# A change to a kernel

A Trainium2 kernel in raw Bass for eight cores. Each change is traced through the code before it is run; then its result is given, and at the end why.

## The inputs

From the reference program:

~~~python
kernel_name = 'mk_macaron_d2_jaxref_r4_1ac6cd'
~~~

The reference program's inputs, by name, type and shape, before any split over the cores:

~~~text
L0_attn_x: float32 [2, 2048, 256]
L0_attn_norm1_w: float32 [256]
L0_attn_norm2_w: float32 [256]
L0_attn_in_proj_w: float32 [1280, 256]
L0_attn_out_proj_w: float32 [256, 256]
L0_attn_fc_w: float32 [1024, 256]
L0_attn_proj_w: float32 [256, 1024]
L0_ffn_gamma: float32 [256]
L0_ffn_beta: float32 [256]
L0_ffn_w_q: float32 [2048, 256]
L0_ffn_keys: float32 [8, 64, 2, 128]
L0_ffn_key_in: float32 [4096, 256]
L0_ffn_key_out: float32 [4096, 256]
L1_attn_wq: float32 [16, 256, 16]
L1_attn_bq: float32 [16, 1, 16]
L1_attn_wk: float32 [16, 256, 16]
L1_attn_bk: float32 [16, 1, 16]
L1_attn_wv: float32 [16, 256, 16]
L1_attn_bv: float32 [16, 1, 16]
L1_attn_wo: float32 [256, 256]
L1_attn_bo: float32 [256]
L1_ffn_gate_W: float32 [256, 8]
L1_ffn_gate_b: float32 [8]
L1_ffn_expert_W: float32 [8, 256, 256]
L1_ffn_expert_b: float32 [8, 256]
~~~

## The kernel

This version passes the check below. Parts that the changes do not touch are left out, as marked.

~~~python
from contextlib import ExitStack
import numpy as np
import concourse.bass as bass
from concourse import mybir
F32 = mybir.dt.float32
F16 = mybir.dt.float16
BF16 = mybir.dt.bfloat16
U32 = mybir.dt.uint32
U16 = mybir.dt.uint16
ALU = mybir.AluOpType
ACT = mybir.ActivationFunctionType
AX_X = mybir.AxisListType.X
P = 128
D = 256
DH = D // P
LN_EPS = 1e-5
def wait_count(eng, sem, count):
    if count > 0:
        eng.wait_ge(sem, count)
# ... lines 20 to 34 left out
    def sb(self, name, shape, dt=F32):
        return self.stack.enter_context(self.nc.sbuf_tensor(f"{self.name}_{name}", shape, dt))
    def ps(self, name, shape, dt=F32):
        return self.stack.enter_context(self.nc.psum_tensor(f"{self.name}_{name}", shape, dt))
    def sem(self, name):
        self.sems.append(self.nc.alloc_semaphore(name=f"{self.name}_{name}"))
        return self.sems[-1]
# ... lines 42 to 53 left out
def row_statistics(c, st, NT, mean, rstd, var_eps=None, x=None, x_in=None):
# ... lines 55 to 61 left out
    def statistics(dve):
# ... lines 63 to 76 left out
        dve.scalar_tensor_tensor(out=w[1][:], in0=w[3][:], scalar=0.25, in1=w[2][:],
                                 op0=ALU.mult, op1=ALU.add).then_inc(var_ready, 1)
# ... lines 79 to 97 left out
def peer_ffn(nc, name, x, st, ident, ident16, NALL, NT, w, yT_dram, keys_dram, x_in=None):
    gamma, beta, w_q, keysT, key_inT, key_out = w
    H, K, NK, KD = 8, 8, 64, 128
    NE = NK * NK
    NJ = NE // P
    JG = 4
    NG = NJ // JG
    HK = H * K
    S = 2 * H * NK
    HM = P // 4
    NB = 4
    MQ = P // 2 // NB
    WS = 4096.0
    KS = 64.0
    PS = 16.0
    RING = 4
    LAG = 3
    LEAD = 4
    with Chip(nc, name) as c:
# ... lines 117 to 134 left out
        with Chip(nc, name + "a") as a:
# ... lines 136 to 139 left out
            RY = 4
# ... lines 141 to 185 left out
            with nc.Block() as block:
# ... lines 187 to 222 left out
                def _(dve):
                    statistics(dve)
                    def y_pair(i, k):
                        wait_count(dve, transposed, i - RY + 1)
                        for a in range(2):
                            t = 2 * i + a
                            ins = dve.tensor_scalar(y[:, i % RY, a, :], tile_of(x, t), mean[:, one(t)], rstd[:, one(t)],
                                                    ALU.subtract, ALU.mult)
                        ins.then_inc(y_ready, 1)
                    def stats_pair(i, k):
                        dve.wait_ge(yT_ready, i + 1)
                        for h in range(DH):
                            st = bst[:, h, i, :]
                            ins = dve.bn_stats(st, yT[:, i % RY, h, :, :].rearrange("p a n -> p (a n)"))
                        ins.then_inc(stats_done, 1)
# ... lines 238 to 250 left out
                    dve.tensor_scalar(rv[:], mv[:, :, 1], 1e-5, None, ALU.add).then_inc(var_ready, 1)
# ... lines 252 to 263 left out
                    dve.tensor_copy(xbias_wide[:], xbias[:].unsqueeze(2).broadcast_to([P, DH, P])).then_inc(affine_ready, 1)
# ... lines 265 to 307 left out
                def _(act):
# ... lines 309 to 324 left out
                    for n, pairs in enumerate(FOLDS):
                        pairs_of(act, FOLDS[n - 1] if n else 2, pairs, yT_pair)
                        act.wait_ge(folded, n + 1)
                        act.activation(wc[:, n // 2, (n % 2) * 512:(n % 2 + 1) * 512], psW[:, n % 2, :],
                                       ACT.Copy).then_inc(fold_copied, 1)
# ... lines 330 to 336 left out
                    for n in range(2):
                        act.wait_ge(shift_done, n + 1)
                        act.activation(shift_high[:, n * 512:(n + 1) * 512], psW[:, n, :], ACT.Copy, scale=KS)
                        act.activation(shift_wide[:, n * 512:(n + 1) * 512], psW[:, n, :], ACT.Copy, scale=KS
                                       ).then_inc(shift_copied, 1)
        with Chip(nc, name + "b") as b:
            sim = b.sb("sim", [P, S])
            top = b.sb("top", [P, 2 * H, K])
            topi = b.sb("topi", [P, 2 * H, K], U32)
            topf = b.sb("topf", [P, K, 2 * H], F16)
            pairs = b.sb("pairs", [P, H * K * K])
            pair = pairs[:].rearrange("p (h a b) -> p h a b", h=H, a=K)
            hot = pairs[:].bitcast(F16).rearrange("p (k n) -> p k n", k=K)
            best = b.sb("best", [P, K, H])
            pick = b.sb("pick", [P, K, H], U16)
            rank = b.sb("rank", [P, 2, HK], U16)
# ... lines 353 to 366 stand in the diff
            left = b.sb("left", [P, 2, HM, P], F16)
            right = b.sb("right", [P, 2, 2, HM, NJ], F16)
            A = b.sb("A", [P, 2, NJ, P])
            G = b.sb("G", [P, RING, JG * P])
            GP = b.sb("GP", [P, RING, 2, JG * P], F16)
            neg_ident = b.sb("neg_ident", [P, P], F16)
            BANKS = 3
            psO = b.ps("psO", [P, BANKS, 512])
# ... lines 375 to 377 left out
            psI = psS[:].bitcast(F16)
            sims_done, sim_copied, sim_used = (
                b.sem(n) for n in ("sims_done", "sim_copied", "sim_used"))
            expo_ready, ex_ready, cat_ready, cat_turned, catT_ready = (
                b.sem(n) for n in ("expo_ready", "ex_ready", "cat_ready", "cat_turned", "catT_ready"))
            factors_ready, built, A_ready = b.sem("factors_ready"), b.sem("built"), b.sem("A_ready")
# ... lines 384 to 389 stand in the diff
            out_high, out_low = b.sem("out_high"), b.sem("out_low")
            SPLITS = {(-LEAD, NG - 1): 4, (1 - LEAD, 0): 2, (1 - LEAD, 1): 2, (1 - LEAD, 2): 2,
                      (2 - LEAD, 0): 3, (2 - LEAD, 1): 3}
            assert sum(SPLITS.values()) == PIECES and JG * P == PIECE
            def splits(t, g):
                first = sum(n for at, n in SPLITS.items() if at < (t, g))
                return range(first, first + SPLITS.get((t, g), 0) if SPLIT_KEYS else first)
            def run(eng, step):
                for t in range(-LEAD, NT):
                    step(t, t // 2)
            def has(t):
# ... lines 401 to 406 stand in the diff
                @block.gpsimd
                def _(pool):
                    pool.iota(iota8[:], [[1, K], [0, 2 * HK]], base=0, channel_multiplier=0)
                    pool.iota(iota128[:], [[1, P]], base=0, channel_multiplier=0,
                              allow_small_or_imprecise_dtypes=True).then_inc(consts, 1)
                    def step(t, i, k=None):
                        for g in range(NG):
                            for i in splits(t, g):
                                pool.wait_ge(out_high, i + 1)
                                pool.tensor_tensor(piece_of(keyout, 1, i), G[:, i % RING, :], piece_of(keyout, 0, i),
                                                   ALU.subtract).then_inc(out_low, 1)
                    run(pool, step)
                @block.sync
                def _(sp):
                    def load_out_keys(i):
                        wait_count(sp, out_low, i - RING + 1)
                        src = key_out.rearrange("(c j) d -> c (j d)", j=NJ)
                        sp.dma_start(G[:, i % RING, :], src[:, i * PIECE:(i + 1) * PIECE]).then_inc(out_in[i % RING], 16)
                    def step(t, i, k=None):
                        k = t % 2 if k is None else k
                        u = t + LEAD
                        if has(u) and u >= LEAD:
                            wait_count(sp, o_done, NG * (u - RT + 1))
# ... lines 430 to 441 left out
                @block.tensor
                def _(pe):
                    PASSES = ((0, 0), (0, 1), (1, 0))
                    def experts(t, g, k, i):
                        if g == 0:
# ... lines 447 to 460 stand in the diff
                            pe.wait_ge(neg_ready, 1)
                        pe.wait_ge(high_ready, NG * t + g + 1)
# ... lines 463 to 469 stand in the diff
                            wait_count(pe, x_added, t - 1)
                        for j in range(JG):
                            jj = g * JG + j
                            for n, (gp, kp) in enumerate(PASSES):
                                mm = pe.matmul(psX[:, k, 0:D], GP[:, g % RING, gp, j * P:(j + 1) * P],
                                               keyout[:, kp, jj * D:(jj + 1) * D],
                                               start=(jj == 0 and n == 0), stop=(jj == NJ - 1 and n == 2))
                        mm.then_inc(prod_used, 1)
                    def build(u, q):
                        h = q // (NB // 2)
                        pe.wait_ge(factors_ready, 2 * u + h + 1)
                        wait_count(pe, A_ready, NB * u + q)
                        for n in range(MQ):
                            m = (q * MQ + n) % HM
                            for part in range(2):
                                for s in range(2):
                                    rows = slice(64 * s, 64 * s + 64)
# ... lines 487 to 499 left out
                    def turn(u):
                        pe.wait_ge(cat_ready, u + 1)
                        wait_count(pe, catT_ready, u)
                        wait_count(pe, sim_copied, 2 * min(u - 2 + LEAD, NT))
                        for n in range(NC):
                            mm = pe.transpose(psI[:, n * P:(n + 1) * P], cat[:, n, :, :].rearrange("p s n -> p (s n)"),
                                              ident16[:])
                        mm.then_inc(cat_turned, 1)
                    def step(t, i, k=None):
                        k = t % 2 if k is None else k
                        for g in range(NG):
# ... lines 511 to 513 left out
                                turn(t + 2)
                            if g % 2 == 1 and has(t + 1):
                                build(t + 1, g // 2)
                            if g >= LAG and has(t):
                                combine(t, g - LAG, k)
                            if g < LAG and has(t - 1):
# ... lines 520 to 526 stand in the diff
                    for g in range(NG - LAG, NG):
                        combine(NT - 1, g, 1)
                @block.scalar
                def _(act):
                    def split_high(t, g):
                        for i in splits(t, g):
                            act.wait_ge(out_in[i % RING], 16 * (i // RING + 1))
                            act.activation(piece_of(keyout, 0, i), G[:, i % RING, :], ACT.Copy, scale=KS)
                            act.activation(G[:, i % RING, :], G[:, i % RING, :], ACT.Copy, scale=KS).then_inc(out_high, 1)
                    def high(t, g):
                        act.wait_ge(prod_ready, NG * t + g + 1)
# ... lines 538 to 551 stand in the diff
                            if has(t):
                                act.wait_ge(o_done, NG * t + g + 1)
                                wait_count(act, prod_ready, NG * t + g - RING + 1)
                                act.activation(G[:, g % RING, :], bank(t, g), ACT.Gelu, scale=1 / KS
                                               ).then_inc(gelu_done, 1)
                            if has(before(t, g, 1)[0]):
                                high(*before(t, g, 1))
                            if g == 2 and has(t + 2):
                                v = t + 2
                                act.wait_ge(cat_turned, v + 1)
# ... lines 562 to 570 stand in the diff
                                turned = topf[:].rearrange("p k r -> p r k")
                                act.activation(turned[:, 0:H, :], topi[:, 0:H, :], ACT.Copy, scale=2.0)
                                act.activation(turned[:, H:2 * H, :], topi[:, H:2 * H, :], ACT.Copy).then_inc(topf_ready, 1)
                            if g % 2 == 1 and has(t + 1):
                                q = g // 2
                                act.wait_ge(built, NB * (t + 1) + q + 1)
                                wait_count(act, prod_ready, NG * t)
                                dst = A[:, 1 - k, :, :].rearrange("p j (s m) -> p s j m", s=2)[:, :, :, q * MQ:(q + 1) * MQ]
                                src = psA[:].rearrange("p s (m j) -> p s j m", j=NJ)
# ... lines 580 to 594 stand in the diff
                    flat = lambda ap: ap.rearrange("p h k -> p (h k)")
                    def product(t, g, k):
                        dve.wait_ge(gelu_done, NG * t + g + 1)
                        if g == 0:
                            dve.wait_ge(A_ready, NB * t + NB)
                        dve.tensor_tensor(bank(t, g), G[:, g % RING, :],
# ... lines 601 to 626 stand in the diff
                                if r % H == 0:
                                    dve.wait_ge(sim_copied, 2 * u + r // H + 1)
                                dve.max(top[:, r, :], sim[:, r * NK:(r + 1) * NK])
                        elif g == 1:
                            dve.drain()
                            for r in range(2 * H):
                                ins = dve.max_index(topi[:, r, :], top[:, r, :], sim[:, r * NK:(r + 1) * NK])
                            ins.then_inc(sim_used, 1)
                            dve.tensor_tensor(pair, top[:, 0:H, :].unsqueeze(3).broadcast_to([P, H, K, K]),
                                              top[:, H:2 * H, :].unsqueeze(2).broadcast_to([P, H, K, K]), ALU.add)
                        elif g == 2:
                            dve.drain()
                            for r in range(H):
                                dve.max(best[:, :, r], pair[:, r, :, :].rearrange("p a b -> p (a b)"))
                        elif g == 3:
                            dve.drain()
                            dve.tensor_tensor(expo[:], best[:], best[:, 0:1, :].broadcast_to([P, K, H]),
                                              ALU.subtract).then_inc(expo_ready, 1)
                            for r in range(H):
                                dve.max_index(pick[:, :, r], best[:, :, r], pair[:, r, :, :].rearrange("p a b -> p (a b)"))
                        elif g == 4:
# ... lines 648 to 651 left out
                            dve.tensor_tensor(hot, rank[:].rearrange("p a n -> p (a n)").unsqueeze(1).broadcast_to([P, K, 2 * HK]),
                                              iota8[:], ALU.is_equal)
                        elif g == 5:
                            dve.wait_ge(topf_ready, u + 1)
                            hv = hot.rearrange("p k (a r h) -> p (k a) r h", a=2, h=H)
                            of = topf[:].rearrange("p k (a h) -> p (k a) h", a=2).unsqueeze(2).broadcast_to([P, 2 * K, K, H])
                            dve.tensor_tensor(hv, hv, of, ALU.mult)
                        elif g == 6:
                            for width in (K // 2, K // 4):
                                dve.drain()
                                dve.tensor_tensor(hot[:, 0:width], hot[:, 0:width], hot[:, width:2 * width], ALU.add)
                            dve.drain()
                            dve.tensor_tensor(ixy[:].rearrange("p a n -> p (a n)"), hot[:, 0], hot[:, 1], ALU.add)
                            dve.drain()
                            dve.tensor_scalar(upper[:], ixy[:, 1, :], float(NJ), None, ALU.is_ge)
# ... lines 667 to 673 stand in the diff
                            dve.scalar_tensor_tensor(out=cat[:, 0, :, :], in0=twice(ixy[:, 1, :]), scalar=float(NJ),
                                                     in1=twice(ixy[:, 0, :]), op0=ALU.is_ge, op1=ALU.add)
# ... lines 676 to 690 stand in the diff
                        dve.scalar_tensor_tensor(out=xt, in0=psX[:, k, 0:D], scalar=0.5 / (PS * KS), in1=xt,
                                                 op0=ALU.mult, op1=ALU.add).then_inc(x_added, 1)
                    def row_stats(t):
                        dve.bn_stats(st[:, t, :], x[:, t, :])
                    def step(t, i, k=None):
                        k = t % 2 if k is None else k
# ... lines 697 to 708 stand in the diff
                                factors(t + 2, 0, g - 4, k)
                            if g == LAG + 2 and (has(t - 1) or has(t + 3)):
                                dve.drain()
                                if has(t - 1):
                                    row_stats(t - 1)
                            if has(t + 3):
# ... lines 715 to 718 left out
                    add_x(NT - 1, 1)
                    dve.drain()
                    row_stats(NT - 1)
def moe_ffn(nc, name, x, st, ident, NT, w, tokens=None, x_stored=None):
    gate_w, gate_b, expert_w, expert_b = w
    E, KTOP = 8, 2
    SCORE_EPS, W_MIN = 1e-4, 0.1
    KS = 512.0
# ... lines 727 to 730 left out
    with Chip(nc, name) as c:
# ... lines 732 to 745 left out
        ex = c.sb("ex", [P, GT, E])
        total = c.sb("total", [P, GT])
# ... lines 748 to 761 left out
        w_high, w_split, parts_ready = c.sem("w_high"), c.sem("w_split"), c.sem("parts_ready")
        gate_done, gate_copied = c.sem("gate_done"), c.sem("gate_copied")
        group_done = c.sem("group_done")
        logits_done, diff_ready, ex_ready, comb_ready = (
            c.sem(n) for n in ("logits_done", "diff_ready", "ex_ready", "comb_ready"))
# ... lines 767 to 772 left out
        def has(n):
            return 0 <= n < NGR
# ... lines 775 to 788 left out
        with nc.Block() as block:
            @block.gpsimd
            def _(pool):
                pool.iota(iota[:], [[1, E]], base=0, channel_multiplier=0).then_inc(consts, 1)
                def step(n, k):
                    for half in range(2 if has(n + 1) else 0):
                        pool.wait_ge(turn_copied, turns_before(n + 1) + half + 1)
                        tiles = slice(2 * half, 2 * half + 2)
                        pool.tensor_tensor(yTp[:, 1 - k, 1, tiles, :, :], yT[:, 1 - k, tiles, :, :],
                                           yTp[:, 1 - k, 0, tiles, :, :], ALU.subtract).then_inc(parts_ready, 1)
# ... lines 799 to 811 left out
            def _(pe):
# ... lines 813 to 849 left out
                def duo(n, u, k):
# ... lines 851 to 853 left out
                    if ep == 0:
                        pe.wait_ge(parts_ready, 2 * n + tp + 1)
# ... lines 856 to 879 left out
            def _(act):
# ... lines 881 to 892 left out
                def step(n, k):
# ... lines 894 to 896 left out
                    if n == -1:
                        act.wait_ge(w_in, 16 * (3 + DH))
                        for h in range(DH):
                            act.activation(ewp[:, 0, h, :], ew[:, h, :], ACT.Copy, scale=KS).then_inc(w_high, 1)
                    if has(n):
                        copy_comb(n)
                    if has(n + 1):
# ... lines 904 to 907 left out
                        act.activation(ex[:], diff[:], ACT.Exp).then_inc(ex_ready, 1)
                run(act, step)
            @block.vector
            def _(dve):
                statistics(dve)
                def normalise(n):
                    wait_count(dve, turned, turns_before(n - 1) + 2 if n > 0 else 0)
                    for a in range(GT):
                        t = GT * n + a
                        ins = dve.tensor_scalar(y[:, a, :], tile_of(x, t), mean[:, one(t)], rstd[:, one(t)],
                                                ALU.subtract, ALU.mult)
                    ins.then_inc(y_ready, 1)
# ... lines 920 to 927 left out
                def route_weights(n, k, piece):
                    wide = lambda ap: ap.unsqueeze(2).broadcast_to([P, GT, E])
                    if piece == 0:
                        dve.wait_ge(ex_ready, n + 1)
# ... lines 932 to 958 left out
                def combine(n, u, k):
                    ep, tp = u % (E // 2), u // (E // 2)
                    for q in range(2):
# ... lines 962 to 965 left out
                        for a in range(2):
                            ta = 2 * tp + a
                            xt = tile_of(x, GT * n + ta)
                            ins = dve.scalar_tensor_tensor(out=xt, in0=psY[:, u % 2, a, q * D:(q + 1) * D],
                                                           scalar=comb[:, k, ta, e:e + 1], in1=xt,
                                                           op0=ALU.mult, op1=ALU.add)
                    ins.then_inc(duo_used, 1)
                def add_bias(n, half):
# ... lines 974 to 977 left out
                    dve.tensor_tensor(xt, psB[:], xt, ALU.add).then_inc(bias_added, 1)
                dve.wait_ge(consts, 1)
                def step(n, k):
                    if n == -1:
                        normalise(0)
                        for h in range(DH):
                            dve.wait_ge(w_high, h + 1)
                            dve.scalar_tensor_tensor(out=ewp[:, 1, h, :], in0=ew[:, h, :], scalar=KS, in1=ewp[:, 0, h, :],
                                                     op0=ALU.mult, op1=ALU.subtract).then_inc(w_split, 1)
                        dve.tensor_scalar(eb[:], eb[:], KS, None, ALU.mult).then_inc(w_split, 1)
# ... lines 988 to 1013 left out
def recurrent_block(nc, name, x, st, ident, NT, SEQ, w):
    norm1, norm2, in_projT, out_projT, fcT, projT = w
    HD = 16
# ... lines 1017 to 1023 left out
    KS = 512.0
# ... lines 1025 to 1027 left out
    with Chip(nc, name) as c:
# ... lines 1029 to 1057 left out
        ms, root2, r2, r2t = (c.sb(n, [P, GT]) for n in ("ms", "root2", "r2", "r2t"))
# ... lines 1059 to 1062 left out
        PR = 3
# ... lines 1064 to 1083 left out
        def before(n, uses):
            return sum(uses(e) for e in range(-2, n))
# ... lines 1086 to 1109 left out
        with nc.Block() as block:
# ... lines 1111 to 1234 left out
            def _(act):
# ... lines 1236 to 1239 left out
                def copy_turned(dst, parts, base, half):
                    cols = slice(2 * half * P, 2 * (half + 1) * P)
                    src = psT[:].rearrange("p (h n) -> p h n", h=DH)
                    act.wait_ge(turned, base + half + 1)
                    act.activation(dst[:, :, cols], src, ACT.Copy)
                    act.activation(parts[:, 0, :, cols], src, ACT.Copy).then_inc(turn_copied, 1)
                def mean_square(n):
# ... lines 1247 to 1252 left out
                    act.activation(root2[:], ms[:], ACT.Sqrt, bias=r_eps[:], scale=1.0 / D).then_inc(root2_ready, 1)
                def hid_parts_high(n, m):
                    act.wait_ge(emptied, fc_base(n) + m + 1)
                    act.activation(hidp[:, 0, m, :], hid[:, m, :], ACT.Copy).then_inc(hid_high, 1)
# ... lines 1257 to 1261 left out
                def in_weights_high(hh):
                    act.wait_ge(w_scaled, hh + 1)
                    act.activation(wip[:, 0, hh, :], wi[:, hh, :], ACT.Copy, scale=KS).then_inc(w_high, 1)
                def step(n, k):
# ... lines 1266 to 1269 left out
                    if runs(n + 1):
                        wait_count(act, mixed_ready, n)
                        for m in range(TILES_P):
                            act.wait_ge(filled, proj_base(n) + m + 1)
                            dst = FIVE[1 - k][:, m // DH, m % DH, :]
                            src = psR[:, (proj_base(n) + m) % PR, :]
                            part = "qkvag"[m // DH]
                            if part in "qv":
                                ins = act.activation(dst, src, ACT.Copy, scale=1 / KS)
                            elif part == "k":
                                ins = act.activation(dst, src, ACT.Tanh, scale=1 / KS)
                            elif part == "a":
                                ins = act.activation(dst, src, ACT.Sigmoid, bias=two_bias[:], scale=1 / KS)
                            else:
                                ins = act.activation(dst, src, ACT.Sigmoid, scale=1 / KS)
                            ins.then_inc(emptied, 1)
# ... lines 1286 to 1296 left out
                    if runs(n - 1):
# ... lines 1298 to 1302 left out
                        for m in range(MF):
                            act.wait_ge(filled, fc_base(n) + m + 1)
                            act.activation(hid[:, m, :], psR[:, (fc_base(n) + m) % PR, :], ACT.Silu, scale=1 / KS).then_inc(emptied, 1)
# ... lines 1306 to 1308 left out
                    if n == -1:
                        act.wait_ge(w_scaled, DH + 1)
                        for w, parts in REST:
                            act.activation(parts[:, 0, :, :], w, ACT.Copy, scale=KS).then_inc(w_high, 1)
                run(act, step)
            @block.vector
            def _(dve):
# ... lines 1316 to 1321 left out
                dve.tensor_scalar(t1[:], t3[:], 1e-6, None, ALU.add).then_inc(sq1_ready, 1)
# ... lines 1323 to 1333 left out
                def in_weights_low(hh):
                    dve.wait_ge(w_high, hh + 1)
                    dve.scalar_tensor_tensor(out=wip[:, 1, hh, :], in0=wi[:, hh, :], scalar=KS, in1=wip[:, 0, hh, :],
                                             op0=ALU.mult, op1=ALU.subtract).then_inc(weights_ready, 1)
# ... lines 1338 to 1345 left out
                def normalise(n):
                    wait_count(dve, turned, turns_h1(n - 3) + 2 if n > 0 else 0)
                    for b in range(GT):
                        t = GT * n + b
                        ins = dve.tensor_scalar(y[:, b, :], tile_of(x, t), mean[:, one(t)], scale1[:, one(t)],
                                                ALU.subtract, ALU.mult)
                    ins.then_inc(y_ready, 1)
                def second_norm(n):
# ... lines 1354 to 1358 left out
                    for b in range(GT):
                        ins = dve.tensor_scalar(h2[:, b, :], x1[:, b, :], r2[:, b:b + 1], None, ALU.mult)
                    ins.then_inc(h2_ready, 1)
# ... lines 1362 to 1367 left out
                def recurrence(n, parity):
# ... lines 1369 to 1410 left out
                    dve.tensor_tensor(mixed[:], acc[:], v, ALU.add).then_inc(mixed_ready, 1)
                def finish(n):
# ... lines 1413 to 1415 left out
                    dve.scalar_tensor_tensor(out=xs, in0=psM[:].rearrange("p a n -> p (a n)"), scalar=RES / KS, in1=xs,
                                             op0=ALU.mult, op1=ALU.add).then_inc(mlp_added, 1)
                def first_residual(n):
# ... lines 1419 to 1425 left out
                    dve.scalar_tensor_tensor(out=x1f, in0=psX[:].rearrange("p a n -> p (a n)"), scalar=RES, in1=x1f,
                                             op0=ALU.mult, op1=ALU.add).then_inc(x1_ready, 1)
# ... lines 1428 to 1431 left out
                def split_rest(e):
                    w, parts = REST[e]
                    dve.wait_ge(w_high, DH + e + 1)
                    dve.scalar_tensor_tensor(out=parts[:, 1, :, :], in0=w, scalar=KS, in1=parts[:, 0, :, :],
                                             op0=ALU.mult, op1=ALU.subtract).then_inc(weights_ready, 1)
# ... lines 1437 to 1471 left out
def attention(nc, name, x, st, ident, identb, NB, NOWN, w, q_dram, k_dram, max_dram):
    wqk, bqk, wv, bv, woT, bo = w
    NH, HD = 16, 16
    NT = NB + NOWN
# ... lines 1476 to 1483 left out
    SCALE = float(1.0 / np.sqrt(HD))
    KB = 4
    ST = NOWN
    VC = 32
    GT = 4
    NG = NT // GT
# ... lines 1490 to 1492 left out
    with Chip(nc, name) as c:
        vaug = c.sb("vaug", [P, NH, NB, HD + 1])
        att = c.sb("att", [P, NH, ST, HD])
        with Chip(nc, name + "a") as a:
# ... lines 1497 to 1519 left out
            with nc.Block() as block:
# ... lines 1521 to 1524 left out
                def _(sp):
# ... lines 1526 to 1534 left out
                    for k in range(2):
                        sp.wait_ge(stored[k], 16 * 3 * DH * len(range(k, NG, 2)))
                @block.vector
                def _(dve):
                    statistics(dve)
                    def normalise(g):
                        wait_count(dve, turned, 2 * (g - 1))
                        for q in range(GT):
                            t = g * GT + q
                            ins = dve.tensor_scalar(y[:, g % 2, q, :], x[:, t, :], mean[:, one(t)], rstd[:, one(t)],
                                                    ALU.subtract, ALU.mult)
                        ins.then_inc(y_ready, 1)
                    def values(g):
                        wide = lambda ap: ap.rearrange("p (n e) -> p n e", n=NH)
                        dve.wait_ge(v_done, g + 1)
                        for t in range(GT):
                            ins = dve.tensor_tensor(vaug[:, :, GT * g + t, 0:HD],
                                                    wide(psV[:, t // 2, (t % 2) * D:(t % 2 + 1) * D]),
                                                    wide(bv_sb[:]), ALU.add)
                        ins.then_inc(v_copied, 1)
# ... lines 1555 to 1628 left out
        with Chip(nc, name + "b") as u_:
# ... lines 1630 to 1640 left out
            inv = u_.sb("inv", [P, ST])
# ... lines 1642 to 1663 left out
            with nc.Block() as block:
# ... lines 1665 to 1753 left out
                def _(act):
                    for n in steps:
                        for t in range(ST):
                            if runs(n):
                                wait_count(act, pv_done, ST * n + t - RP + 1)
                                for kb in range(KB):
                                    at = NB * n + KB * t + kb
                                    act.wait_ge(keys_done, at + 1)
                                    act.activation(pt[:, (ST * n + t) % RP, kb, :], psE[:, at % 3, :], ACT.Exp,
                                                   scale=SCALE).then_inc(exp_ready, 1)
                            if t == 1 and runs(n - 1):
                                act.wait_ge(pv_done, ST * n)
                                wait_count(act, o_turned, n - 1)
                                act.activation(oS[:], psO[:], ACT.Copy).then_inc(o_copied, 1)
                @block.vector
                def _(dve):
                    dve.wait_ge(consts, 1)
                    part_of = lambda j: mcat[:, j * ST:(j + 1) * ST]
                    def maxima(v):
# ... lines 1773 to 1783 left out
                        dve.tensor_tensor(part_of(2), mr[:], part_of(1), ALU.subtract).then_inc(m_ready, 1)
                    for n in steps:
                        for t in range(ST):
# ... lines 1787 to 1800 left out
                            if t == T_OUT and runs(n - 1):
# ... lines 1802 to 1804 left out
                                dve.tensor_reduce(osum[:], ov[:, :, 0:HD + 1, :], AX_X, ALU.add).then_inc(slot_read, 1)
# ... lines 1806 to 1810 left out
        with Chip(nc, name + "c") as o:
# ... lines 1812 to 1818 left out
            with nc.Block() as block:
# ... lines 1820 to 1824 left out
                def _(dve):
# ... lines 1826 to 1832 left out
                    for t in range(ST):
                        dve.wait_ge(projected, t + 1)
                        xt = x[:, NB + t, :]
                        dve.tensor_tensor(xt, psY[:, t % 2, 0:D], xt, ALU.add).then_inc(added, 1)
# ... lines 1837 to 1904 left out
def build(nc, a, out, q_dram, k_dram, max_dram, yT_dram, keys_dram):
    tokens = out.rearrange("(t p) d -> p t d", p=P)
    x_in = a["x"].rearrange("(t p) d -> p t d", p=P)
    NALL, NB, NOWN = x_in.shape[1], SEQ // P, tokens.shape[1]
# ... lines 1909 to 1925 left out
def kernel(L0_attn_x, L0_attn_norm1_w, L0_attn_norm2_w, L0_attn_in_proj_w, L0_attn_out_proj_w, L0_attn_fc_w,
# ... lines 1927 to 1931 left out
    weights = {
# ... lines 1933 to 1943 left out
    weights = {n: np.ascontiguousarray(v) for n, v in weights.items()}
# ... lines 1945 to 1966 left out
~~~

## The check

Each version is built for the chip and then run in the instruction-level simulator with its race detector on. The run must end, and the outputs must be finite and agree with the reference within bounds. A version can fail by a data race, a semaphore race, a deadlock, NaN or inf, wrong values, a read of memory that it has not written, or a refusal by the build. The simulator fills memory that was never written with NaN and refuses most reads of bytes that still belong to an earlier tile.

## Change 1, to the kernel above

~~~diff
--- before.py
+++ after.py
@@ -353,14 +353,14 @@
             ixy = b.sb("ixy", [P, 2, HK], F16)
             upper = b.sb("upper", [P, HK], F16)
             expo = b.sb("expo", [P, K, H])
-            ex = b.sb("ex", [P, K, H])
+            ex = b.sb("ex", [P, 2, K, H])
             total = b.sb("total", [P, H])
             inv = b.sb("inv", [P, H])
             wt = b.sb("wt", [P, HK])
             NC = 4
             RUN = 4
             cat = b.sb("cat", [P, NC, 2, HK], F16)
-            catT = b.sb("catT", [P, 2, NC, P // 2, RUN], F16)
+            catT = b.sb("catT", [P, 2, 2, NC, HM, RUN], F16)
             iota8 = b.sb("iota8", [P, K, 2 * HK], U16)
             iota128 = b.sb("iota128", [P, P], F16)
             spot = b.sb("spot", [P, HM, NJ], F16)
@@ -384,6 +384,7 @@
             o_done, gelu_done, prod_ready, prod_used, x_added = (
                 b.sem(n) for n in ("o_done", "gelu_done", "prod_ready", "prod_used", "x_added"))
             high_ready, rest_ready, parts_ready = b.sem("high_ready"), b.sem("rest_ready"), b.sem("parts_ready")
+            vec_parts_ready = b.sem("vec_parts_ready")
             neg_ready, topf_ready = b.sem("neg_ready"), b.sem("topf_ready")
             consts = b.sem("consts")
             out_in = [b.sem(f"out_in{k}") for k in range(RING)]
@@ -401,6 +402,13 @@
                 return 0 <= t < NT
             def bank(t, g):
                 return psO[:, (NG * t + g) % BANKS, :]
+            VEC_LOWS = (1, 2, 4, 5, 6)
+            LOWS = tuple(g for g in range(NG) if g not in VEC_LOWS)
+            def wait_parts(eng, t, g):
+                if g in VEC_LOWS:
+                    eng.wait_ge(vec_parts_ready, len(VEC_LOWS) * t + VEC_LOWS.index(g) + 1)
+                else:
+                    eng.wait_ge(parts_ready, len(LOWS) * t + LOWS.index(g) + 1)
             def before(t, g, back):
                 return divmod(NG * t + g - back, NG)
             with nc.Block() as block:
@@ -447,14 +455,15 @@
                             pe.wait_ge(y_in[t % RT], 16 * (t // RT + 1))
                         if t == 0 and g == 0 and not SPLIT_KEYS:
                             pe.wait_ge(keys_there, 16 * len(KEYS))
-                        wait_count(pe, parts_ready, NG * t + g + 1 - BANKS)
+                        if has(before(t, g, BANKS)[0]):
+                            wait_parts(pe, *before(t, g, BANKS))
                         for j in range(JG):
                             for h in range(DH):
                                 at = h * NE + (g * JG + j) * P
                                 for n, (kp, yp) in enumerate(PASSES):
                                     mm = pe.matmul(bank(t, g)[:, j * P:(j + 1) * P], keyin[:, kp, at:at + P],
                                                    yTp[:, t % RT, yp, h, :], start=(j == 0 and h == 0 and n == 0),
-                                                   stop=False, skip_group_check=True)
+                                                   stop=(g in VEC_LOWS and n == 2), skip_group_check=True)
                         mm.then_inc(o_done, 1)
                     def subtract(t, g):
                         if t == 0 and g == 0:
@@ -463,7 +472,7 @@
                         pe.matmul(bank(t, g), neg_ident[:], GP[:, g % RING, 0, :], start=False, stop=True,
                                   skip_group_check=True).then_inc(rest_ready, 1)
                     def combine(t, g, k):
-                        pe.wait_ge(parts_ready, NG * t + g + 1)
+                        wait_parts(pe, t, g)
                         if t == 0 and g == 0 and SPLIT_KEYS:
                             pe.wait_ge(out_low, PIECES)
                         if g == 0:
@@ -520,7 +529,7 @@
                                 combine(t - 1, NG - LAG + g, 1 - k)
                             if g in (3, 5) and has(t + LEAD):
                                 similarities(t + LEAD, g // 5)
-                            if has(before(t, g, 1)[0]):
+                            if has(before(t, g, 1)[0]) and before(t, g, 1)[1] in LOWS:
                                 subtract(*before(t, g, 1))
                     run(pe, step)
                     subtract(NT - 1, NG - 1)
@@ -538,14 +547,14 @@
                         wait_count(act, prod_used, NG * t + g - RING + 1)
                         act.activation(GP[:, g % RING, 0, :], bank(t, g), ACT.Copy).then_inc(high_ready, 1)
                     def low(t, g):
-                        act.wait_ge(rest_ready, NG * t + g + 1)
+                        act.wait_ge(rest_ready, len(LOWS) * t + LOWS.index(g) + 1)
                         act.activation(GP[:, g % RING, 1, :], bank(t, g), ACT.Copy).then_inc(parts_ready, 1)
                     def step(t, i, k=None):
                         k = t % 2 if k is None else k
                         u = t + LEAD
                         for g in range(NG):
                             split_high(t, g)
-                            if has(before(t, g, 2)[0]):
+                            if has(before(t, g, 2)[0]) and before(t, g, 2)[1] in LOWS:
                                 low(*before(t, g, 2))
                             if t == 0 and g == 0 and SPLIT_KEYS:
                                 act.wait_ge(out_low, PIECES)
@@ -562,9 +571,10 @@
                                 wait_count(act, factors_ready, 2 * v - 2)
                                 for s in range(2):
                                     src = psI[64 * s:64 * s + 64, 0:NC * P].rearrange("p (n s m) -> p n s m", n=NC, s=2)
-                                    ins = act.activation(catT[64 * s:64 * s + 64, k, :, :, :],
-                                                         src[:, :, s, :].unsqueeze(3).broadcast_to([64, NC, P // 2, RUN]),
-                                                         ACT.Copy)
+                                    for h in range(2):
+                                        ins = act.activation(catT[64 * s:64 * s + 64, k, h, :, :, :],
+                                                             src[:, :, s, h * HM:(h + 1) * HM].unsqueeze(3)
+                                                             .broadcast_to([64, NC, HM, RUN]), ACT.Copy)
                                 ins.then_inc(catT_ready, 1)
                             if g == 3 and has(t + 3):
                                 act.wait_ge(sim_used, t + 4)
@@ -580,15 +590,14 @@
                                 act.activation(dst, src, ACT.Copy, scale=PS / WS).then_inc(A_ready, 1)
                             if g == 6 and has(t + 3):
                                 act.wait_ge(expo_ready, t + 4)
-                                act.activation(ex[:], expo[:], ACT.Exp, scale=1 / KS).then_inc(ex_ready, 1)
-                            if g in (4, 6) and has(u):
-                                half = g // 6
+                                act.activation(ex[:], expo[:].unsqueeze(1).broadcast_to([P, 2, K, H]), ACT.Exp, scale=1 / KS).then_inc(ex_ready, 1)
+                            if g in (4, 7) and has(u):
+                                half = g // 7
                                 act.wait_ge(sims_done, 2 * u + half + 1)
                                 wait_count(act, sim_used, u)
                                 act.activation(sim[:, half * 512:(half + 1) * 512], psS[:], ACT.Copy).then_inc(sim_copied, 1)
                     run(act, step)
                     high(NT - 1, NG - 1)
-                    low(NT - 1, NG - 2)
                     low(NT - 1, NG - 1)
                 @block.vector
                 def _(dve):
@@ -601,26 +610,26 @@
                                           A[:, k, g * JG:(g + 1) * JG, :].rearrange("p j n -> p (j n)"),
                                           ALU.mult).then_inc(prod_ready, 1)
                     def factors(u, h, stage, k):
-                        ms = slice(h * HM, (h + 1) * HM)
                         def cells(ap):
                             return ap.rearrange("p m (c r) -> p m c r", r=RUN)
                         def count(width):
                             return (iota128[:, 0:width].rearrange("p (c r) -> p c r", r=RUN).unsqueeze(1)
                                     .broadcast_to([P, HM, width // RUN, RUN]))
                         def row(n, width):
-                            return catT[:, k, n, ms, :].unsqueeze(2).broadcast_to([P, HM, width // RUN, RUN])
+                            return catT[:, k, h, n, :, :].unsqueeze(2).broadcast_to([P, HM, width // RUN, RUN])
                         if stage == 0:
                             dve.wait_ge(catT_ready, u + 1)
                             wait_count(dve, built, NB * (u - 1) + (NB // 2) * (h + 1))
                             dve.tensor_tensor(cells(left[:, h]), count(P), row(0, P), ALU.is_equal)
                         elif stage == 1:
                             dve.tensor_tensor(cells(spot[:]), count(NJ), row(1, NJ), ALU.is_equal)
-                        elif stage == 2:
+                        else:
                             dve.drain()
-                            dve.tensor_tensor(cells(right[:, h, 1]), cells(spot[:]), row(3, NJ), ALU.mult)
-                        else:
-                            dve.tensor_tensor(cells(right[:, h, 0]), cells(spot[:]), row(2, NJ), ALU.mult
-                                              ).then_inc(factors_ready, 1)
+                            C = NJ // RUN
+                            once = cells(spot[:]).unsqueeze(1).broadcast_to([P, 2, HM, C, RUN])
+                            weights = catT[:, k, h, 2:4, :, :].unsqueeze(3).broadcast_to([P, 2, HM, C, RUN])
+                            dve.tensor_tensor(right[:, h].rearrange("p n m (c r) -> p n m c r", r=RUN), once, weights,
+                                              ALU.mult).then_inc(factors_ready, 1)
                     def picks(u, g):
                         if g == 0:
                             for r in range(2 * H):
@@ -667,7 +676,7 @@
                         else:
                             twice = lambda ap: ap.unsqueeze(1).broadcast_to([P, 2, HK])
                             dve.wait_ge(ex_ready, u + 1)
-                            dve.tensor_reduce(total[:], ex[:].rearrange("p k h -> p h k"), AX_X, ALU.add)
+                            dve.tensor_reduce(total[:], ex[:, 0].rearrange("p k h -> p h k"), AX_X, ALU.add)
                             dve.drain()
                             wait_count(dve, cat_turned, u)
                             dve.reciprocal(inv[:], total[:])
@@ -676,15 +685,20 @@
                             dve.scalar_tensor_tensor(out=cat[:, 1, :, :], in0=twice(upper[:]), scalar=-float(NJ),
                                                      in1=twice(ixy[:, 1, :]), op0=ALU.mult, op1=ALU.add)
                             dve.drain()
-                            weighted = lambda out: dve.scalar_tensor_tensor(
-                                out=out, in0=ex[:], scalar=WS, in1=inv[:].unsqueeze(1).broadcast_to([P, K, H]),
-                                op0=ALU.mult, op1=ALU.mult)
-                            weighted(wt[:].rearrange("p (k h) -> p k h", h=H))
-                            for n in range(2):
-                                weighted(cat[:, 2, n, :].rearrange("p (k h) -> p k h", h=H))
+                            dve.scalar_tensor_tensor(
+                                out=wt[:].rearrange("p (k h) -> p k h", h=H), in0=ex[:, 0], scalar=WS,
+                                in1=inv[:].unsqueeze(1).broadcast_to([P, K, H]), op0=ALU.mult, op1=ALU.mult)
+                            dve.scalar_tensor_tensor(
+                                out=cat[:, 2, :, :].rearrange("p n (k h) -> p (n k) h", h=H), scalar=WS,
+                                in0=ex[:].rearrange("p n k h -> p (n k) h"), op0=ALU.mult, op1=ALU.mult,
+                                in1=inv[:].unsqueeze(1).broadcast_to([P, 2 * K, H]))
                             dve.drain()
                             dve.tensor_tensor(cat[:, 3, :, :], twice(wt[:]), cat[:, 2, :, :], ALU.subtract
                                               ).then_inc(cat_ready, 1)
+                    def low(t, g):
+                        dve.wait_ge(high_ready, NG * t + g + 1)
+                        dve.tensor_tensor(GP[:, g % RING, 1, :], bank(t, g), GP[:, g % RING, 0, :], ALU.subtract
+                                          ).then_inc(vec_parts_ready, 1)
                     def add_x(t, k):
                         dve.wait_ge(prod_used, NG * t + NG)
                         xt = tile_of(x, t)
@@ -697,12 +711,10 @@
                         for g in range(NG):
                             if g == LAG + 1 and has(t - 1):
                                 add_x(t - 1, 1 - k)
-                            if g == 3 and has(t + 1):
-                                factors(t + 1, 1, 3, 1 - k)
-                            if g == 7 and has(t + 2):
-                                factors(t + 2, 0, 3, k)
                             if has(t):
                                 product(t, g, k)
+                                if g - 1 in VEC_LOWS:
+                                    low(t, g - 1)
                             if g < 3 and has(t + 1):
                                 factors(t + 1, 1, g, 1 - k)
                             if 4 <= g < 7 and has(t + 2):
~~~

### Trace

1. Hunks in order.
 - `ex` becomes [P,2,K,H]; `catT` becomes [P,2,2,NC,HM,RUN].
 - `vec_parts_ready` is added.
 - `VEC_LOWS`=(1,2,4,5,6), `LOWS`=(0,3,7) and `wait_parts` are added.
 - PE: the bank wait in `experts`, its `stop` flag, the wait in `combine`, and which groups run `subtract`.
 - ACT: which groups run `low`, the `catT` copy per h, a doubled `Exp`, the second sim copy moved from g=6 to g=7, and one tail `low` removed.
 - DVE: `factors` in three stages, `picks` g=7 on the doubled `ex`, a new `low` on `bank` and `GP`, and the stage-3 calls removed.

2. Sizes. The old `catT` holds 2·4·64·4 = 2048 fp16 per partition; the new one holds 2·2·4·32·4 = 2048. `ex` grows from 256 to 512 bytes. The growth is small and the full total cannot be formed from the printed lines.

3. Do the split counters count right? PE runs `subtract` at step (t,g) for `before(t,g,1)`, so group 0 at g=1, group 3 at g=4 and group 7 at (t+1,0). Thus `rest_ready` goes 3t+1, 3t+2, 3t+3, matching `len(LOWS) * t + LOWS.index(g) + 1`. ACT `low` runs at g=2, g=5 and (t+1,1), raising `parts_ready` in the same order. DVE `low(t, g - 1)` runs at g=2,3,5,6,7 for groups 1,2,4,5,6, raising `vec_parts_ready` by 5 per t in index order. Each semaphore has one incrementing engine, so no wait can be met by another source.

4. Tail. PE still calls `subtract(NT - 1, NG - 1)`, group 7. ACT keeps `high(NT-1,7)` and `low(NT-1,7)`. Group 6 of the last tile is done by DVE at g=7, inside `has(t)`. The last combines, 5, 6 and 7, find vec, vec and ACT parts. Every group has exactly one producer of its low half.

5. Is bank reuse ordered? There are three banks, with index (8t+g)%3. For (0,0) to (0,2), `before` gives t=-1 and no wait. `experts(0,3)` waits for parts of (0,0) on ACT; `experts(0,4)` waits for (0,1) at vec count 1. `experts(5,0)` waits for (4,5): 5·4+3+1=24. DVE `low(4,5)` is the 24th increment. The last bank reader is therefore finished before PE writes.

6. Can DVE `low` meet ACT or PE in the same bank? `dve.wait_ge(high_ready, NG * t + g + 1)` puts it behind ACT's read, which itself waited for the product's write. `subtract` no longer touches these groups. ACT's next use of the bank, the Gelu of group g+3, waits on `o_done`, which lies behind `wait_parts`. No PSUM collision and no stale product follows.

7. Is the `GP` slot free when DVE writes half 1? ACT `high` waits `prod_used` ≥ NG·t+g-3 before writing half 0, meaning `combine` of group g-4 has ended. DVE sits behind `high_ready`, so it inherits that. `combine` waits on the low half, which implies the high half. The operands are one PSUM fp32 input, one SBUF fp16 input and an SBUF output, all starting at partition 0. The skill's PSUM page permits one PSUM tensor input on VectorE. The value is product minus its fp16 rounding, the same quantity that neg_ident produced.

8. The flag `stop=(g in VEC_LOWS and n == 2)` also fires at h=0, before the h=1 passes. Does that break the sum? The Trainium skill's PSUM page says the last-matmul flag acts like no flag, and of these two flags only the first-matmul flag clears bits. The h=1 matmuls have start=False on columns whose bits are set, so they add. `skip_group_check=True` is present. Starting columns j+1 clears the bits of finished columns, but the vec groups add nothing later.

9. Could the new DVE wait close a cycle? DVE at (t,3) does `product(t,3)`, then waits for high(t,2). ACT at (t,3) issues Gelu(t,3), then high(t,2), which needs product(t,2) (done) and `prod_used` for group t,-2, combined at PE (t,1). PE at (t,3) needs parts(t,0): ACT low at (t,2), after PE subtract at (t,1). For g=7, high(t,6) needs combine(t,2), PE step 5, needing DVE low(t,2), step 3. Across tiles, `add_x(t-1)` at g=4 needs combine(t-1,7), which needs ACT low at (t,1) and PE subtract at (t,0). Every edge points backwards.

10. The sim copy at g=7. The half is g//7, so 0 then 1, and `2 * u + half + 1` holds. PE's second `similarities` at g=5 needs the first copy, still at g=4. `turn(t+2)` waits for 2·min(t+4,NT), whose last copy is now at ACT (t-1,7). That ACT step needs `o_done(t-1,7)`, build(t,3) and product(t-1,6), all issued before the next tile's turn. DVE `picks(t+3,0)` at (t,0) needs the same copy. No cycle. The exact position of `turn` is in left-out lines, but it is unchanged and within step t.

11. `catT` contents. ACT writes slot k, half h from m columns h·32 to h·32+31, where `ms` formerly sliced. `ins` is the last of four in ACT's FIFO. The slot guard 2v-2 still equals both halves of v-2, since `factors` still increments once per h. Order is (0,0) at t=-2, (0,1) at t=-1 g=2, (1,0) at t=-1 g=6: counts 1, 2, 3, matching 2u+h+1.

12. Merged stage 2. n=0 takes row 2, n=1 row 3, landing in `right[:, h, 0]` and `right[:, h, 1]` as before. `dve.drain()` covers `spot` from stage 1. `built` is awaited in stage 0 for this half.

13. Do the five-dimension views fit? The skill's scalar-operand page gives this form three 3-D patterns. Output: all four free dims contiguous, one run of 2048. `once`: [0,2],[1,1024]. `weights`: n step 128, m step 4 count 32, so n and m fold into [4,64], then [0,8],[1,4], three dims. It fits if the builder folds adjacent dims per operand; that folding is not printed.

14. `ex`. ACT writes both copies from broadcast `expo`, three free dims. `total` and `wt` read copy 0; `cat[:, 2]` folds n (step 64) with k (step 8) into 16 rows. `inv` broadcasts over 2K. Drains stand between `total` and `reciprocal`, between `inv` and its use, and before the subtraction. The overwrite of `ex` waits for `expo_ready`, issued after the previous g=7 picks with drains between.

15. Weighing: no printed line leads to a fault. The riskiest new access is DVE `low` on `bank` and `GP`, closed by `dve.wait_ge(high_ready, NG * t + g + 1)` together with `wait_parts(pe, *before(t, g, BANKS))`. What remains is a possible build refusal over the four-free-dim operand or the early stop flag. The forecast is a pass.

Verdict before the run: it passes the check (chance of passing: 84 in 100).

### Result

The version passed the check. It also gave the right result on a Trainium2 chip.

## Why change 1 passed

A near version read memory that it had not written, or went out of bounds:

~~~text
RuntimeError: Attempt to read data for sbuf tensor peer0b_right (id: 62) accessed memory that's potentially conflicting with
  - peer0a_yTh (line 36, 
~~~

From that version to this one (the hunks that bear on the fault; 6 others are left out):

~~~diff
--- before.py
+++ after.py
@@ -712,8 +712,4 @@
                             if g == LAG + 1 and has(t - 1):
                                 add_x(t - 1, 1 - k)
-                            if g == 3 and has(t + 1):
-                                factors(t + 1, 1, 3, 1 - k)
-                            if g == 7 and has(t + 2):
-                                factors(t + 2, 0, 3, k)
                             if has(t):
                                 product(t, g, k)
~~~

The call sites are where this could most easily have broken. After the merge, `factors` has an `else` branch that writes both parts of `right[:, h]` and ends in `.then_inc(factors_ready, 1)`. The passing version calls it for stages 0 to 2, once each per half. So the count is 2u+h+1 only once half h is written, and that is what `build` awaits with `pe.wait_ge(factors_ready, 2 * u + h + 1)`.

The near version still had the stage-3 calls at g 3 and 7. With the merged body, stage 3 falls into the same `else`, so half 0 of tile 0 adds one at t=-2, g 6 and a second at g 7. The count is then 2 with half 1 unwritten, since its product is issued only at t=-1, g 2. `build(0, 2)` has h=1 and waits for exactly 2, so it can read `right[:, 1]` too early.

The message says a read of `peer0b_right` met bytes of `peer0a_yTh`, an earlier tensor. It does not name the instruction, so that read is likely this matmul. The deciding rule comes from the code: one increment per finished half.

The trace in hindsight. The forecast was right, and step 11 decided it: "`factors` still increments once per h", with counts 1, 2, 3.

Step 8 is false at "Starting columns j+1 clears the bits of finished columns". The code has `start=(j == 0 and h == 0 and n == 0)`, so only the first matmul of the bank clears bits. Columns of j 1 to 3 are first written without the flag, and `subtract` can still add for groups 0, 3 and 7.

Step 13 left open the folding of the merged operands, and step 15 the early stop flag; the passing build and the right chip result settle both for this kernel. Step 10 leaned on left-out lines for `turn` and the `picks` call.

To carry over. When stages of a pipelined helper are merged into an `else` that increments a semaphore, list every call site and count the increments per half against the consumer's wait.
